# A change to a kernel

A Trainium2 kernel in raw Bass. Each change is traced through the code before it is run; then its result is given, and at the end why.

## The kernel

This version passes the check below. Parts that the changes do not touch are left out, as marked.

~~~python
from contextlib import ExitStack
import concourse.bass as bass
from concourse import mybir
P = 128
TILES = 8
SLOTS = 4
GROUP = P * TILES
WIN = 2 * P
F32 = mybir.dt.float32
BF16 = mybir.dt.bfloat16
FP8 = mybir.dt.float8e4
I32 = mybir.dt.int32
ALU = mybir.AluOpType
ACT = mybir.ActivationFunctionType
AX = mybir.AxisListType.X
HOPS = 10
START = 4
HC2 = 64
ALPHA = 0.1
EPS = 1e-5
CAP = 32
# ... lines 22 to 28 stand in the diff
    E = src.shape[0]
    DE = edge_attr.shape[1]
    H = W2.shape[0]
    KS = D + DE
    NB = -(-N // P)
    NFULL = N // P
    NREST = N - NFULL * P
    GFULL = E // GROUP
    EREST = E - GFULL * GROUP
    TP = EREST // TILES
    NG = -(-E // GROUP)
    NG += -NG % SLOTS
    WINDOWS = -(-NB // 2)
    HALF = TILES // 2
    HC = H + 1
    assert EREST % TILES == 0 and sum(NSRC) == NB and NB % 7 == 0
    NGRP = -(-NB // QB4)
    NSB = NB + 1
    SLOTW = NGRP * NSB
    NBATCH = len(NSRC)
    FIRST_TILE = [sum(NTILE[:b]) for b in range(NBATCH)]
    G_COLS = [n * P // 4 for n in NSRC]
    BATCH_COLS = [g + n * P // 2 for g, n in zip(G_COLS, NTILE)]
    BATCH_AT = [sum(BATCH_COLS[:b]) for b in range(NBATCH)]
    ROW_COLS = sum(BATCH_COLS)
    KEYS = 2 * NB
    ctx = ExitStack()
    with ctx:
        def sb(name, shape, dt=F32):
            return ctx.enter_context(nc.sbuf_tensor(name, shape, dt))
        def pb(name, shape, dt=F32):
            return ctx.enter_context(nc.psum_tensor(name, shape, dt))
        sems_by_name = {}
        def sem(name):
            if name not in sems_by_name:
                sems_by_name[name] = ctx.enter_context(nc.semaphore(name))
            return sems_by_name[name]
        def stage():
            held, names = ExitStack(), {}
            def local(name):
                if name not in names:
                    names[name] = held.enter_context(nc.semaphore(name))
                return names[name]
            return held, local
        src_i = sb("src_i", [P, NG + SLOTS, TILES], I32)
        dst_f = sb("dst_f", [P, NG + SLOTS, TILES])
        wslot = sb("wslot", [P, SLOTW])
        wgt = wslot[:, 0:(NG + 1) * TILES].rearrange("p (g k) -> p g k", k=TILES)
        base0 = sb("base0", [P, NG + 1])
        base = sb("base", [P, NG + 1])
        base_blk = sb("base_blk", [1, NG + 1], I32)
        sweep0 = sb("sweep0", [P, 1])
        near = sb("near", [P, 1])
        sorted_ok = sb("sorted_ok", [P, 1])
        sweeps_i = sb("sweeps_i", [1, 2], I32)
        idx_ov = sb("idx_ov", [P, NGRP], I32)
        idx_now = sb("idx_now", [P, OVR], I32)
        ov_rows = sb("ov_rows", [P, OVR, D])
        xc_raw = sb("xc", [P, (NB + 1) * D])
        xc = xc_raw[:, 0:NB * D].rearrange("p (b f) -> p b f", f=D)
        f01_raw = sb("f01", [P, NGRP * QB4 * D])
        f01 = f01_raw[:, 0:NB * D].rearrange("p (b f) -> p b f", f=D)
        indeg = sb("indeg", [P, NB])
        outdeg = sb("outdeg", [P, NB])
        TMP_COLS = max(NB * D, 2 * 2 * HALF * P + 2 * HALF * P + HALF * (3 * H + 1) + 2 * P)
        A_TMP = (NB + 1) * HC
        A_HOT = A_TMP + TMP_COLS
        A_PARTS = A_HOT + SLOTS * TILES * WIN // 2
        A_MSG = A_PARTS + SLOTS * TILES * 3 * D // 2
        A_END = 30144
        assert A_MSG + SLOTS * TILES * D <= A_END
        arena = sb("arena", [P, A_END])
        def part(at, n, dt=F32):
            return arena[:, at:at + n] if dt == F32 else arena[:, at:at + n].bitcast(dt)
        acc = part(0, A_TMP)
        tmp_raw = part(A_TMP, TMP_COLS)
        tmp = tmp_raw[:, 0:NB * D].rearrange("p (b f) -> p b f", f=D)
        onehot_b = part(A_HOT, SLOTS * TILES * WIN // 2, BF16).rearrange("p (u k n) -> p u k n", u=SLOTS, k=TILES)
        parts48 = part(A_PARTS, SLOTS * TILES * 3 * D // 2, BF16).rearrange("p (u k f) -> p u k f", u=SLOTS, k=TILES)
        msg = part(A_MSG, SLOTS * TILES * D).rearrange("p (u k f) -> p u k f", u=SLOTS, k=TILES)
        work = part(A_HOT, SLOTS * TILES * WIN // 2)
        idx = sb("idx", [P, SLOTS, TILES], I32)
        lol = sb("lol", [P, SLOTS, TILES])
# ... lines 112 to 119 stand in the diff
        row_i = sb("row_i", [P, 1], I32)
        row = sb("row", [P, 1])
        ident = sb("ident", [P, P])
        ones = sb("ones", [P, P])
        banks = pb("banks", [P, 8, 512])
        ps = [banks[:, 2 * i:2 * i + 2, :] for i in range(3)]
        psT, ps1, ps2 = ps[1][:, 0, :], ps[1][:, 1, :], ps[2][:, 0, :]
        degrees = banks[:, 6, 0:NB]
        table = nc.dram_tensor("node_table", (NB * P, D), F32).ap()
        table_v = table.rearrange("(p b) f -> p b f", p=P)
        gs = nc.dram_tensor("onehots", (NGRP * P, ROW_COLS), F32).ap()
        def clear(sems, gathers=()):
            for s in gathers:
                nc.gpsimd.dma_reset(range(s.num, s.num + 1))
            if gathers:
                nc.all_engine_barrier()
            for s in [*sems, *gathers]:
                nc.sync.sem_clear(s)
            nc.all_engine_barrier()
        def onehots(to, which):
            return nc.vector.tensor_tensor(to, iota[:, 0:to.shape[2]].unsqueeze(1).broadcast_to(to.shape),
                                           which.unsqueeze(2).broadcast_to(to.shape), ALU.is_equal)
        def slot_sems(name):
            return [sem(f"{name}{u}") for u in range(SLOTS)]
        def load_nodes(eng, to, frm, done):
            n = 0
            eng.dma_start(to[:, 0:NFULL, :], frm[0:NFULL * P, :].rearrange("(b p) f -> p b f", p=P)).then_inc(done, 16)
            n += 16
            if NREST:
                eng.dma_start(to[0:NREST, NFULL, :], frm[NFULL * P:N, :]).then_inc(done, 16)
                n += 16
            return n
        i_zero, i_src, i_x, i_dst, i_wgt, i_const, i_chk, i_iota = (
            sem(n) for n in ("prep_zeroed", "src_in", "x_in", "dst_in", "wgt_in", "prep_const",
                             "prep_check", "prep_iota"))
        i_step, i_sum, i_tab = sem("prep_step"), sem("prep_sum"), sem("table_stored")
        with nc.Block() as block:
            dst_i = acc[:, 0:(NG + 1) * TILES].bitcast(I32).rearrange("p (g k) -> p g k", k=TILES)
            first_i = work[:, 2048:2048 + NG + 1].bitcast(I32)
            first_f = work[:, 3072:3072 + NG + 1]
            chk = sb("chk", [P, 8])
# ... lines 161 to 180 left out
            def _(dve):
# ... lines 182 to 204 left out
                link(nc.vector.tensor_tensor(off, dst_f[:, 0:NG + 1, :], base0[:, :].unsqueeze(2).broadcast_to([P, NG + 1, TILES]), ALU.subtract))
# ... lines 206 to 217 left out
                link(nc.vector.tensor_tensor(rise, base0[:, 1:NG], base0[:, 0:NG - 1], ALU.subtract))
# ... lines 219 to 231 left out
                link(nc.vector.memset(f01_raw[:, NB * D:NGRP * QB4 * D], 0.0))
# ... lines 233 to 236 left out
                link(nc.vector.tensor_copy(src_lo[:, :, :], lo_i))
                link(nc.vector.memset(src_hi[:, GFULL:NG + 1, :], -1.0))
                for g, p in ((slice(0, GFULL), P), (slice(GFULL, GFULL + 1), TP)):
                    if p and (g.stop > g.start):
                        link(nc.vector.tensor_tensor(src_hi[0:p, g, :], src_i[0:p, g, :], src_lo[0:p, g, :], ALU.subtract))
                        link(nc.vector.tensor_scalar(src_hi[0:p, g, :], src_hi[0:p, g, :], 1.0 / P, None, ALU.mult))
                        link(nc.vector.scalar_tensor_tensor(src_i[0:p, g, :], src_lo[0:p, g, :], float(NB), src_hi[0:p, g, :], ALU.mult, ALU.add))
# ... lines 244 to 268 left out
        with nc.Block() as block:
            @block.sync
            def _(sp):
# ... lines 272 to 281 left out
                for to, frm in ((b2_r, b2), (b3_r, b3), (l2b_r, L2_b), (l3b_r, L3_b), (gam_r, gamma), (bet_r, beta)):
                    sp.dma_start(to[:, :], frm.rearrange("(a f) -> a f", a=1).broadcast_to([P, frm.shape[0]])).then_inc(par, 16)
# ... lines 284 to 290 left out
            def _(dve):
# ... lines 292 to 305 left out
                b2_top = b2_r[0:32, :].bitcast(BF16).rearrange("p (f two) -> p f two", two=2)[:, :, 1]
                rest, chosen = b2_rest[:, 0:H], b2_rest[:, H:2 * H]
                rest_top = b2_rest[:, 0:H].bitcast(BF16).rearrange("p (f two) -> p f two", two=2)[:, :, 1]
                for c in range(3):
                    link(nc.vector.tensor_scalar(b2_row[:, c:c + 1], row[0:32, :], float(c), None, ALU.is_equal))
                link(nc.vector.tensor_tensor(rest, b2_r[0:32, :], b2_top, ALU.subtract))
                link(nc.vector.tensor_scalar(chosen, b2_top, b2_row[:, 0:1], None, ALU.mult))
                link(nc.vector.scalar_tensor_tensor(chosen, rest_top, b2_row[:, 1:2], chosen, ALU.mult, ALU.add))
                link(nc.vector.tensor_tensor(rest, rest, rest_top, ALU.subtract))
                link(nc.vector.scalar_tensor_tensor(chosen, rest, b2_row[:, 2:3], chosen, ALU.mult, ALU.add))
                link(nc.vector.tensor_copy(b2_parts[:, :].rearrange("p (k f) -> p k f", k=HALF), chosen.unsqueeze(1).broadcast_to([32, HALF, H])))
# ... lines 317 to 335 left out
        with nc.Block() as block:
            @block.vector
            def _(dve):
# ... lines 339 to 344 left out
                link(nc.vector.tensor_tensor(off, dst_f[:, 0:NG, :], base0[:, 0:NG].unsqueeze(2).broadcast_to(all_slots), ALU.subtract))
                link(nc.vector.tensor_scalar(upper, off, float(P) - 0.5, None, ALU.is_gt))
                link(nc.vector.scalar_tensor_tensor(key, upper, float(NB), src_hi[:, 0:NG, :], ALU.mult, ALU.add))
                link(nc.vector.scalar_tensor_tensor(off, upper, -float(P), off, ALU.mult, ALU.add))
                link(nc.vector.scalar_tensor_tensor(v, src_hi[:, 0:NG, :], float(P), src_lo[:, 0:NG, :], ALU.mult, ALU.add))
# ... lines 350 to 356 left out
        with nc.Block() as block:
            ranks = [banks[:, 2 * u:2 * u + 2, :] for u in range(2)]
            totals = [banks[:, 4 + u, 0:KEYS] for u in range(2)]
            @block.gpsimd
            def _(pool):
                with pool.Fori(0, NG // 2) as t:
# ... lines 363 to 373 left out
            def _(pe):
                pe.sem_inc(carried_in, 1)
                with pe.Fori(0, NG // 2) as t:
# ... lines 377 to 391 left out
            def _(act):
                with act.Fori(0, NG // 2) as t:
# ... lines 394 to 409 left out
            def _(dve):
                dve.sem_inc(ranked, START)
                dve.sem_inc(read_out, 2)
                with dve.Fori(0, NG // 2) as t:
# ... lines 414 to 430 left out
        with nc.Block() as block:
            over, over_up, over_low, k_low, k_up = temp[0:5]
            per_group = banks[:, 0:4, 0:NG]
            def each_slot(v):
                return v.unsqueeze(2).broadcast_to(all_slots)
            @block.vector
            def _(dve):
# ... lines 438 to 444 left out
                link(nc.vector.tensor_tensor(over_low, over, over_up, ALU.subtract))
# ... lines 446 to 457 left out
                link(nc.vector.tensor_tensor(c_tmp[:, 1:NG], base0[:, 1:NG], base0[:, 0:NG - 1], ALU.subtract))
# ... lines 459 to 474 left out
                link(nc.vector.tensor_tensor(k_up, k_up, k_low, ALU.subtract))
                link(nc.vector.tensor_tensor(k_up, k_up, upper, ALU.mult))
                link(nc.vector.tensor_tensor(k_low, k_low, k_up, ALU.add))
                link(nc.vector.tensor_tensor(k_low, k_low, rk, ALU.subtract))
# ... lines 479 to 481 left out
                link(nc.vector.tensor_scalar(k_up, src_hi[:, 0:NG, :], -1.0, float(NB), ALU.mult, ALU.add))
                link(nc.vector.tensor_tensor(k_up, k_up, over, ALU.mult))
                link(nc.vector.tensor_tensor(src_tile, src_hi[:, 0:NG, :], k_up, ALU.add))
# ... lines 485 to 488 left out
                link(nc.vector.tensor_scalar(chk_rank[0:1, 0:1], banks[0:1, 4, 1:2], 0.5, None, ALU.is_lt))
                link(nc.vector.tensor_tensor(sweeps_i[:, 1:2], chk_rank[0:1, 0:1], sorted_ok[0:1, 0:1], ALU.mult))
            @block.tensor
            def _(pe):
# ... lines 493 to 498 left out
                nc.tensor.matmul(banks[:, 4, 0:2], ones[:, :], chk_rank[:, 0:2], start=True, stop=True).then_inc(k_flag, 1)
# ... lines 500 to 504 left out
        def aggregate_block(weighted):
# ... lines 506 to 511 left out
            with nc.Block() as block:
                def at(t, j):
                    return t * TG + j, j % SLOTS, t * (TG // SLOTS) + j // SLOTS
                @block.scalar
                def _(act):
                    def set_indices(t, j):
                        l, u, n = at(t, j)
# ... lines 519 to 522 left out
                    with act.Fori(0, turns) as t:
                        for j in range(TG):
                            set_indices(t, j + SLOTS - 1)
                            l, u, n = at(t, j)
# ... lines 527 to 534 left out
                def _(pool):
                    def claim(t, j):
                        l, u, n = at(t, j)
# ... lines 538 to 540 left out
                    def gather(u, k):
                        pool.indirect_dma_start(
                            out=msg[:, u, k, :], out_offset=None, in_=table,
                            in_offset=bass.IndirectOffsetOnAxis(ap=idx[:, u, k:k + 1], axis=0),
                        ).then_inc(gathered[u], 16)
                    with pool.Fori(0, turns) as t:
                        for j in range(TG):
                            claim(t, j)
                            for k in range(TILES):
                                gather(j % SLOTS, k)
                @block.vector
                def _(dve):
# ... lines 553 to 558 left out
                    def make_onehots(t, j):
                        l, u, n = at(t, j)
                        g = l
                        dve.wait_ge(summed[u], n + 1)
                        nc.vector.tensor_scalar(dloc[:, u, :], dst_f[:, bass.ds(g, 1), :].rearrange("p a k -> p (a k)"),
                                                base[:, bass.ds(g, 1)], None, ALU.subtract).then_inc(step, 1)
# ... lines 565 to 568 left out
                    def add_sums(t, j):
                        l, u, n = at(t, j)
# ... lines 571 to 577 left out
                    with dve.Fori(0, turns) as t:
                        for j in range(TG):
                            l, u, n = at(t, j)
                            make_onehots(t, j + 1)
                            if weighted:
                                dve.wait_ge(gathered[u], n * (16 * TILES) + 16 * TILES)
                                nc.vector.tensor_tensor(msg[:, u, :, :], msg[:, u, :, :], wl[:, u, :].unsqueeze(2).broadcast_to([P, TILES, D]),
# ... lines 585 to 588 left out
                            nc.vector.tensor_tensor(msg[:, u, :, :], msg[:, u, :, :], parts48[:, u, :, 0:D], ALU.subtract).then_inc(rest, 1)
                            dve.wait_ge(middle, l + 1)
                            nc.vector.tensor_tensor(parts48[:, u, :, 2 * D:3 * D], msg[:, u, :, :], parts48[:, u, :, D:2 * D],
                                                    ALU.subtract).then_inc(parts_ready, 1)
# ... lines 593 to 595 left out
                def _(pe):
# ... lines 597 to 599 left out
                    with pe.Fori(0, turns) as t:
                        for j in range(TG):
                            l, u, n = at(t, j)
# ... lines 603 to 611 left out
        def aggregate_all(weighted):
            with nc.Fori(0, sweeps):
                aggregate_block(weighted)
        def count_sources():
# ... lines 616 to 618 left out
            with nc.Block() as block:
                @block.vector
                def _(dve):
                    nc.vector.memset(outdeg[:, :], 0.0).then_inc(step, 1)
                    dve.sem_inc(counted, 1)
                    with dve.Fori(0, NG) as g:
                        dve.wait_ge(counted, g + 1)
                        onehots(keys[:, :, 0, :], src_lo[:, bass.ds(g, 1), :].rearrange("p a k -> p (a k)"))
                        onehots(keys[:, :, 1, 0:NB], src_hi[:, bass.ds(g, 1), :].rearrange("p a k -> p (a k)")).then_inc(shown, 1)
# ... lines 628 to 631 left out
                def _(pe):
                    with pe.Fori(0, NG) as g:
# ... lines 634 to 640 left out
        accD_raw = arena[:, 0:NGRP * QB4 * D]
# ... lines 642 to 670 left out
        def place_slots():
            held, local = stage()
            slots = part(0, NGRP * QB4 * NSB)
# ... lines 674 to 678 left out
            with nc.Block() as block:
                @block.gpsimd
                def _(pool):
                    with pool.Fori(0, NG // 2) as t:
# ... lines 683 to 692 left out
                def _(dve):
                    def add_slots(g, u):
# ... lines 695 to 698 left out
                        nc.vector.tensor_tensor(here, here, banks[:, u, 0:NSB], ALU.add).then_inc(placed, 1)
# ... lines 700 to 703 left out
                    with dve.Fori(0, NG // 2) as t:
                        for u in range(2):
                            g = t * 2 + u
                            dve.wait_ge(valued, g + 1)
                            nc.vector.tensor_tensor(by_row, iota[:, 0:2 * CAP].unsqueeze(1).broadcast_to([P, TILES, 2 * CAP]),
                                                    slot_row[:, bass.ds(g, 1), :].rearrange("p a k -> p (a k)").unsqueeze(2).broadcast_to([P, TILES, 2 * CAP]),
# ... lines 710 to 713 left out
                            nc.vector.tensor_tensor(values[u], by_row.unsqueeze(2).broadcast_to(shape),
                                                    slot_val[:, bass.ds(g, 1), :, :].rearrange("p a k v -> p (a k) v").unsqueeze(3).broadcast_to(shape),
# ... lines 716 to 720 left out
                def _(pe):
                    pe.sem_inc(summed, 2)
                    with pe.Fori(0, NG // 2) as t:
                        for u in range(2):
# ... lines 725 to 728 left out
                            for k in range(TILES):
                                m = nc.tensor.matmul(banks[:, u, 0:NSB], values[u][:, k, :, :].rearrange("p v n -> p (v n)"), by_tile[u][:, k, :],
# ... lines 731 to 734 left out
            slots_v = slots.rearrange("p (d q s) -> p d q s", q=QB4, s=NSB)
            lo_key, dst_key = part(0, SLOTW), part(SLOTW, SLOTW)
            moved, m_zero, d_step = local("slots_moved"), local("slots_zeroed"), local("decode_step")
            with nc.Block() as block:
                def move(eng, v):
                    n = 0
                    for q in range(QB4):
                        rows = slice(q * CAP, (q + 1) * CAP)
                        for h in range(2):
                            frm = slots_v[(v * 2 + h) * CAP:(v * 2 + h + 1) * CAP, :, :, :]
                            to = plane[v * 2 + h].rearrange("p (d s) -> p d s", s=NSB)[rows, :, :]
# ... lines 746 to 749 left out
                            else:
                                eng.dma_start(to[:, 1:NGRP, :], frm[:, 0:NGRP - 1, QB4 - 1, :]).then_inc(moved, 16)
# ... lines 752 to 760 left out
                def _(dve):
# ... lines 762 to 768 left out
                    dve.wait_ge(moved, 16 * 4 * QB4)
                    a, src_n, dst_n = (plane[i].bitcast(I32) for i in (1, 2, 3))
                    filled = plane[0]
                    link(nc.vector.tensor_tensor(wslot[:, :], plane[2], plane[3], ALU.add))
# ... lines 773 to 783 left out
                    link(nc.vector.tensor_copy(part(28900 + P, NGRP), ov[1]))
# ... lines 785 to 790 left out
            turned = [banks[:, 3 * u:3 * u + 3, :].rearrange("p a n -> p (a n)").bitcast(BF16) for u in range(2)]
            src_hot, turned_done, g_kept, s_hot_p, s_hot_v = (local(f"pack_{n}") for n in ("src_hot", "turned", "g_kept", "s_hot_p", "s_hot_v"))
            sent = [local(f"pack_sent{b}") for b in range(NBATCH)]
# ... lines 794 to 796 left out
            hi_key = part(28900 + P, NGRP)
# ... lines 798 to 800 left out
            def one_hot(eng, to, keys, n):
                shape = [P, n, P]
                return eng.tensor_tensor(to.rearrange("p (t e) -> p t e", e=P), iota[:, 0:P].unsqueeze(1).broadcast_to(shape),
                                         keys.unsqueeze(2).broadcast_to(shape), ALU.is_equal)
            def s_part(b):
                return packed[:, BATCH_AT[b] + G_COLS[b]:BATCH_AT[b] + BATCH_COLS[b]].bitcast(BF16)
            with nc.Block() as block:
                @block.vector
                def _(dve):
                    nc.vector.memset(degrees, 0.0).then_inc(deg_zero, 1)
                    with dve.Fori(0, NGRP) as d:
                        for b in range(NBATCH):
                            dve.wait_ge(turned_done, d * NBATCH + (b + 1))
                            if NTILE[b] > NSRC[b]:
                                nc.vector.tensor_scalar(hi_hot, iota[:, 0:NB], hi_key[:, bass.ds(d, 1)], None, ALU.is_equal)
                            one_hot(nc.vector, hot_src[b % 2][:, 0:NTILE[b] * P], lo_key[:, bass.ds(d * NSB + FIRST_TILE[b], NTILE[b])],
                                    NTILE[b]).then_inc(src_hot, 1)
                            if b >= POOL_S:
                                dve.wait_ge(sent[b], d * 16 + 16)
                                one_hot(nc.vector, s_part(b), dst_key[:, bass.ds(d * NSB + FIRST_TILE[b], NTILE[b])], NTILE[b]).then_inc(s_hot_v, 1)
                    dve.wait_ge(turned_done, NGRP * NBATCH + 2)
                    nc.vector.tensor_copy(outdeg[:, :], degrees)
                @block.gpsimd
                def _(pool):
                    pool.sem_inc(s_hot_p, 1)
                    with pool.Fori(0, NGRP) as d:
# ... lines 827 to 829 left out
                        for b in range(POOL_S):
                            pool.wait_ge(sent[b], d * 16 + 16)
                            pool.sem_inc(sent_seen_p, 1)
                            for i in range(NTILE[b]):
# ... lines 834 to 837 left out
                def _(pe):
# ... lines 839 to 841 left out
                    with pe.Fori(0, NGRP) as d:
                        for b in range(NBATCH):
                            pe.wait_ge(src_hot, d * NBATCH + (b + 1))
                            pe.wait_ge(g_kept, d * NBATCH + (b + 1))
                            for i in range(NSRC[b]):
                                s = FIRST_TILE[b] + i
                                nc.tensor.matmul(degrees[:, s:s + 1], hot_src[b % 2][:, i * P:(i + 1) * P], ones_b[:, 0:1], start=False, stop=True,
                                                 skip_group_check=True)
                            if NTILE[b] > NSRC[b]:
                                nc.tensor.matmul(degrees, hot_src[b % 2][:, NSRC[b] * P:NTILE[b] * P], hi_hot, start=False, stop=True, skip_group_check=True)
                            for i in range(NSRC[b]):
                                m = nc.tensor.transpose(turned[b % 2][:, i * P:(i + 1) * P], hot_src[b % 2][:, i * P:(i + 1) * P], ident_b[:, :])
                            m.then_inc(turned_done, 1)
                @block.scalar
                def _(act):
                    with act.Fori(0, NGRP) as d:
                        for b in range(NBATCH):
                            act.wait_ge(turned_done, d * NBATCH + (b + 3))
                            act.wait_ge(sent[b], d * 16 + 16)
                            act.sem_inc(sent_seen, 1)
                            g_part = packed[:, BATCH_AT[b]:BATCH_AT[b] + G_COLS[b]].bitcast(FP8)
                            for i in range(0, NSRC[b], 8):
                                n = min(8, NSRC[b] - i)
                                m = nc.scalar.copy(g_part[:, i * P:(i + n) * P], turned[b % 2][:, i * P:(i + n) * P], saturate=True)
                            m.then_inc(g_kept, 1)
                @block.sync
                def _(sp):
                    for b in range(NBATCH):
                        sp.sem_inc(sent[b], 16)
                    with sp.Fori(0, NGRP) as d:
                        for b in range(NBATCH):
                            sp.wait_ge(g_kept, d * NBATCH + (b + 3))
                            sp.sem_inc(both_seen, 1)
                            if b < POOL_S:
                                sp.wait_ge(s_hot_p, d * POOL_S + (b + 2))
                            else:
                                sp.wait_ge(s_hot_v, d * (NBATCH - POOL_S) + (b - POOL_S + 1))
                            sp.sem_inc(both_seen, 1)
                            sp.dma_start(gs[bass.ds(d * P, P), BATCH_AT[b]:BATCH_AT[b] + BATCH_COLS[b]],
                                         packed[:, BATCH_AT[b]:BATCH_AT[b] + BATCH_COLS[b]]).then_inc(sent[b], 16)
                    for b in range(NBATCH):
                        sp.wait_ge(sent[b], 16 * NGRP + 16)
            clear([deg_zero, s_picked, sent_seen, sent_seen_p, both_seen, src_hot, turned_done, g_kept, s_hot_p, s_hot_v, *sent])
            held.close()
        XCH = 7
        XBL = NB // XCH
        x_rest = part(4800, 4800)
        group_sum = part(19400, QB4 * D).rearrange("p (q f) -> p q f", q=QB4)
# ... lines 890 to 897 stand in the diff
            held, local = stage()
            x_split = x_raw.bitcast(BF16).rearrange("p (n two) -> p n two", two=2)
            rest_split = x_rest.bitcast(BF16).rearrange("p (n two) -> p n two", two=2)
            x_taken, x_resting, x_ready, x_stored = (local(f"mul_{n}") for n in ("x_taken", "x_rest", "x_ready", "x_stored"))
            folded, slot_seen, ov_seen, g_seen, ov_picked, g_done, s_done, m_done, r_done, lo_done, evac, ov_done = (
                local(f"mul_{n}") for n in ("folded", "slot_seen", "overflow_seen", "gather_seen", "overflow_picked", "gathered", "scattered", "weighted", "rest", "low", "evacuated", "overflow"))
            ring_in = [local(f"mul_ring_in{b}") for b in range(NBATCH)]
            ov_in = [local(f"mul_ov_in{u}") for u in range(OVR)]
            def chunk(c, n=D):
                return slice(c * XBL * D, (c + 1) * XBL * D)
            with nc.Block() as block:
                @block.sync
                def _(sp):
                    def fetch(d, b):
                        sp.dma_start(ring[b], gs[bass.ds(d * P, P), BATCH_AT[b]:BATCH_AT[b] + BATCH_COLS[b]]).then_inc(ring_in[b], 16)
                    for b in range(NBATCH):
                        fetch(0, b)
                    if again:
                        sp.wait_ge(x_taken, XCH)
# ... lines 917 to 923 stand in the diff
                    @block.scalar
                    def _(act):
                        for c in range(XCH):
                            nc.scalar.copy(x_raw[:, chunk(c)], accD_raw[:, chunk(c)]).then_inc(x_taken, 1)
                @block.gpsimd
                def _(pool):
                    for c in range(XCH):
# ... lines 931 to 943 stand in the diff
                                    pool.wait_ge(ov_done, t * OVR + (i + 1))
                                    nc.gpsimd.tensor_copy(idx_now[:, i:i + 1], idx_ov[:, bass.ds(t * OVR + i, 1)]).then_inc(ov_picked, 1)
                                    pool.wait_ge(ov_picked, t * OVR + (i + 1))
                                    pool.sem_inc(ov_seen, 1)
                                    pool.indirect_dma_start(
# ... lines 949 to 954 stand in the diff
                        here = accD_raw[:, bass.ds(d * (QB4 * D), QB4 * D)].rearrange("p (q f) -> p q f", q=QB4)
                        start = frm[:, bass.ds(d * (QB4 * D), QB4 * D)].rearrange("p (q f) -> p q f", q=QB4)
                        dve.wait_ge(folded, d + 1)
                        nc.vector.tensor_reduce(group_sum, banks[:, 4:8, 0:3 * D].rearrange("p q (c f) -> p q f c", c=3), AX, ALU.add).then_inc(evac, 1)
                        dve.wait_ge(evac, d + 2)
                        nc.vector.tensor_tensor(here, start, group_sum, ALU.add).then_inc(folded, 1)
                    for c in range(XCH):
                        if again:
                            dve.wait_ge(x_taken, c + 1)
                        nc.vector.tensor_tensor(x_rest[:, chunk(c)], x_raw[:, chunk(c)], x_split[:, chunk(c), 1], ALU.subtract).then_inc(x_resting, 1)
# ... lines 965 to 986 stand in the diff
                                dve.wait_ge(m_done, n + 3)
# ... lines 988 to 1000 stand in the diff
                    def gather(d, b):
                        pe.wait_ge(ring_in[b], d * 16 + 16)
                        pe.wait_ge(m_done, d * NBATCH + (b + 1))
                        pe.sem_inc(g_seen, 1)
                        hot = ring[b][:, 0:G_COLS[b]].bitcast(FP8)
                        half = NSRC[b] // 2
                        for i in range(NSRC[b]):
                            s = FIRST_TILE[b] + i
                            if i == 0 or s % XBL == 0:
                                pe.wait_ge(x_ready, s // XBL + 1)
                            cols = slice(s * D, (s + 1) * D)
                            to = banks[:, 2 * (b % 2) + i // half, i % half * D:(i % half + 1) * D]
# ... lines 1013 to 1019 stand in the diff
                        if b == 0:
                            pe.wait_ge(evac, d + 1)
                        hot = ring[b][:, G_COLS[b]:BATCH_COLS[b]].bitcast(BF16)
# ... lines 1023 to 1042 stand in the diff
            with nc.If(fast_ok == 1):
                spmm(x_raw, accD_raw, False)
            with nc.Else():
                aggregate_all(False)
        start_hop()
        with nc.If(fast_ok == 1):
            place_slots()
            with nc.Block() as block:
                @block.vector
                def _(dve):
                    nc.vector.tensor_copy(accD, fcur)
                    nc.vector.memset(accD_raw[:, NB * D:NGRP * QB4 * D], 0.0)
            with nc.Fori(0, HOPS):
                spmm(xc_raw, f01_raw, True)
            with nc.Block() as block:
                @block.vector
                def _(dve):
                    nc.vector.tensor_copy(fcur, accD)
        with nc.Else():
            with nc.Fori(0, HOPS):
                aggregate_all(True)
                end_hop()
            count_sources()
        x_again, x_in_again = sem("x_again"), sem("x_in_again")
        with nc.Block() as block:
            @block.vector
            def _(dve):
                nc.vector.memset(f01[:, NB - 1, :], 0.0).then_inc(x_again, 1)
                nc.vector.memset(acc[:, :], 0.0)
                nc.vector.memset(wslot[:, :], 1.0)
            @block.sync
            def _(sp):
                sp.wait_ge(x_again, 1)
                load_nodes(sp, f01, x, x_in_again)
                sp.wait_ge(x_in_again, 32 if NREST else 16)
        s1 = sb("ln_sum", [P, NB])
        s2 = sb("ln_var", [P, NB])
        def layernorm(x, y, to):
            step, sq, rt = sem("ln_step"), sem("ln_squared"), sem("ln_root")
            with nc.Block() as block:
                @block.vector
                def _(dve):
# ... lines 1085 to 1093 left out
                    link(nc.vector.tensor_tensor(to, to, s1[:, :].unsqueeze(2).broadcast_to(wide), ALU.subtract))
# ... lines 1095 to 1099 left out
                    link(nc.vector.tensor_tensor(to, to, s2[:, :].unsqueeze(2).broadcast_to(wide), ALU.mult))
# ... lines 1101 to 1119 left out
        AT = SLOTS * TILES * KS
        HT = AT + SLOTS * TILES * DE
        rows = f01_raw[:, 0:AT].rearrange("p (u k f) -> p u k f", u=SLOTS, k=TILES)
        attr = f01_raw[:, AT:HT].rearrange("p (u k f) -> p u k f", u=SLOTS, k=TILES)
        xwin = f01_raw[:, HT:HT + SLOTS * 2 * D].rearrange("p (u h f) -> p u h f", u=SLOTS, h=2)
        HOT_COLS = SLOTS * TILES * WIN
        hot = part(A_TMP, HOT_COLS).rearrange("p (u k n) -> p u k n", u=SLOTS, k=TILES)
        hot_half = part(A_TMP, HOT_COLS, BF16).rearrange("p (u k n two) -> p u k n two", u=SLOTS, k=TILES, two=2)
# ... lines 1128 to 1132 left out
        assert T_AT + 8 * HQ + 2 * HALF * HC <= A_END and HT + SLOTS * 2 * D <= NGRP * QB4 * D
        psH = banks[:, 5, :].bitcast(BF16)
        totals = [banks[:, 0:2, 0:HC], banks[:, 6:8, 0:HC]]
# ... lines 1136 to 1151 left out
        with nc.Fori(0, sweeps):
            with nc.Block() as block:
                @block.sync
                def _(sp):
# ... lines 1156 to 1161 left out
                    with sp.Fori(1, NT - 1) as t:
# ... lines 1163 to 1175 left out
                def _(pool):
                    with pool.Fori(0, NT) as t:
                        for u in range(SLOTS):
# ... lines 1179 to 1181 left out
                            for k in range(TILES):
                                pool.indirect_dma_start(
                                    out=rows[:, u, k, 0:D], out_offset=None, in_=table,
# ... lines 1185 to 1187 left out
                def _(act):
# ... lines 1189 to 1198 left out
                    with act.Fori(0, NG // TG) as t:
# ... lines 1200 to 1223 left out
                def _(dve):
# ... lines 1225 to 1233 left out
                    def make_onehots(g, u):
                        dve.wait_ge(summed_q, g * 2 + (SUMMED - 6))
                        nc.vector.tensor_scalar(dloc[:, u, :], dst_f[:, bass.ds(g, 1), :].rearrange("p a k -> p (a k)"),
                                                base[:, bass.ds(g, 1)], None, ALU.subtract).then_inc(window_step, 1)
# ... lines 1238 to 1240 left out
                        onehots(hot[:, u, 0:HALF, :], dloc[:, u, 0:HALF])
                        onehots(hot[:, u, HALF:TILES, :], dloc[:, u, HALF:TILES]).then_inc(hot_ready, 1)
                    make_onehots(0, 0)
                    with dve.Fori(0, NG // TG) as t:
                        for i in range(QB + 4):
                            if i < QB and i % 2 == 0:
# ... lines 1247 to 1249 left out
                                nc.vector.tensor_copy(rows[:, u, :, D:KS], attr[:, u, :, :]).then_inc(attr_placed, 1)
# ... lines 1251 to 1259 left out
                def _(pe):
# ... lines 1261 to 1265 left out
                    with pe.Fori(0, NG // TG) as t:
                        for i in range(QB + 4):
# ... lines 1268 to 1281 left out
                            if 1 <= i <= QB:
# ... lines 1283 to 1292 left out
                                for k in range(HALF):
                                    m = nc.tensor.transpose(psT[0:KS, k * P:(k + 1) * P], rows[:, u, k0 + k, :], ident[:, :])
# ... lines 1295 to 1305 left out
                            if 4 <= i:
# ... lines 1307 to 1311 left out
                                for k in range(HALF):
                                    for h in range(2):
                                        m = nc.tensor.matmul(totals[g % 2][:, h, :], hot[:, u, k0 + k, h * P:(h + 1) * P], h2[:, j, k, :],
# ... lines 1315 to 1321 left out
        def node_linear(width, frm, weight, to):
# ... lines 1323 to 1327 left out
            def turns(eng, turn):
                if TURNS > 2:
                    with eng.Fori(0, TURNS // 2 - 1) as h:
                        turn(h * 2, 0, True)
                        turn(h * 2 + 1, 1, True)
                turn(TURNS - 2, 0, True)
                turn(TURNS - 1, 1, False)
            with nc.Block() as block:
                @block.vector
                def _(dve):
                    def turn(c, v, more):
                        if more:
                            dve.wait_ge(turned, c + 1)
                            dve.sem_inc(carried, 1)
                            nc.vector.tensor_copy(stage, frm((c + 1) * CH, CH)).then_inc(staged, 1)
                        dve.wait_ge(mapped, c + 3)
                        dve.sem_inc(carried, 1)
                        nc.vector.tensor_copy(to(c * CH, CH), ps[0][:, v, 0:CH * D].rearrange("p (c f) -> p c f", c=CH)).then_inc(placed, 1)
                    nc.vector.tensor_copy(stage, frm(0, CH)).then_inc(staged, 1)
                    turns(dve, turn)
                @block.tensor
                def _(pe):
# ... lines 1350 to 1354 left out
                    def turn(c, v, more):
                        if more:
                            pe.wait_ge(staged, c + 2)
                            pe.wait_ge(kept, c + 1)
                            transposes(1 - v)
                        pe.wait_ge(kept, c + 2)
                        pe.wait_ge(placed, c + 1)
                        for b in range(CH):
                            m = nc.tensor.matmul(ps[0][:, v, b * D:(b + 1) * D], stageT[v][:, b * P:(b + 1) * P], weight[:, :], start=True, stop=True)
                        m.then_inc(mapped, 1)
# ... lines 1365 to 1369 left out
                    turns(pe, turn)
                @block.scalar
                def _(act):
                    def turn(c, v, more):
                        act.wait_ge(turned, c + 1)
                        act.wait_ge(mapped, c + 1)
                        m = nc.scalar.copy(stageT[v][:, 0:F * P], ps[1 + v][0:width, 0, 0:F * P])
                        if CH > F:
                            m = nc.scalar.copy(stageT[v][:, F * P:CH * P], ps[1 + v][0:width, 1, 0:(CH - F) * P])
                        m.then_inc(kept, 1)
                    turns(act, turn)
            clear([staged, turned, kept, mapped, placed, carried, carried_pe])
        wide = [P, NB, D]
        def steps(body):
            step, asked, rooted = sem("steps_step"), sem("steps_asked"), sem("steps_rooted")
            roots = []
            with nc.Block() as block:
# ... lines 1387 to 1400 left out
                def _(act):
                    for i, (at, v) in enumerate(roots):
                        act.wait_ge(asked, i + 1)
                        act.wait_ge(step, at)
# ... lines 1405 to 1411 left out
        def over(v):
            return v.unsqueeze(2).broadcast_to(wide)
        def along(v):
            return v.unsqueeze(1).broadcast_to(wide)
# ... lines 1416 to 1424 left out
        def l2_in(link, root):
# ... lines 1426 to 1428 left out
            link(nc.vector.memset(acc[:, 0:NGRP * QB4 * D], 0.0))
# ... lines 1430 to 1448 left out
        def l3_in(link, root):
# ... lines 1450 to 1453 left out
            link(nc.vector.memset(acc[:, NB * D:NGRP * QB4 * D], 0.0))
# ... lines 1455 to 1469 left out
        def bn_var(link, root):
            link(nc.vector.tensor_scalar(fsum[:, :], ps[0][:, 0, 0:D], 1.0 / N, None, ALU.mult))
            link(nc.vector.tensor_tensor(accD, accD, along(fsum[:, :]), ALU.subtract))
# ... lines 1473 to 1512 left out
~~~

## The check

Each version is built for the chip and then run in the instruction-level simulator with its race detector on. The run must end, and the outputs must be finite and agree with the reference within bounds. A version can fail by a data race, a semaphore race, a deadlock, NaN or inf, wrong values, a read of memory that it has not written, or a refusal by the build. The simulator fills memory that was never written with NaN and refuses most reads of bytes that still belong to an earlier tile.

## Change 1, to the kernel above

~~~diff
--- before.py
+++ after.py
@@ -22,7 +22,7 @@
 QB4 = P // CAP
 NSRC = (18, 16, 16, 16, 16, 16)
 NTILE = (18, 16, 16, 16, 16, 17)
-OVR = 5
+OVR = 4
 def build(nc, x, src, dst, edge_attr, edge_weight, W1, b1, W2, b2, W3, b3, L2_W, L2_b,
           L3_W, L3_b, gamma, beta, out):
     N, D = x.shape
@@ -112,8 +112,8 @@
         hil = sb("hil", [P, SLOTS, TILES])
         dloc = sb("dloc", [P, SLOTS, TILES])
         wl = sb("wl", [P, SLOTS, TILES])
-        src_lo = sb("src_lo", [P, NG + 1, TILES])
-        src_hi = sb("src_hi", [P, NG + 1, TILES])
+        src_parts = sb("src_parts", [P, 2 * (NG + 1) * TILES])
+        src_lo, src_hi = (src_parts[:, i * (NG + 1) * TILES:(i + 1) * (NG + 1) * TILES].rearrange("p (g k) -> p g k", k=TILES) for i in range(2))
         valid = sb("valid", [P, 1])
         iota_i = sb("iota_i", [P, WIN], I32)
         iota = sb("iota", [P, WIN])
@@ -890,8 +890,12 @@
         x_low = part(9600, 2400, BF16)
         RING_AT, MP_AT = 19776, 12000
         MT = max(NTILE)
-        mp = part(MP_AT, 3 * 3 * MT * D).rearrange("p (r c t f) -> p r c t f", r=3, c=3, t=MT)
-        mp_b = part(MP_AT, 3 * 3 * MT * D, BF16).rearrange("p (r c t f two) -> p r c t f two", r=3, c=3, t=MT, two=2)
+        MPC = 3 * MT * D
+        mp_raw = [part(MP_AT + r * MPC, MPC) for r in range(3)] + [src_parts[:, 0:MPC]]
+        mp = [m.rearrange("p (c t f) -> p c t f", c=3, t=MT) for m in mp_raw]
+        mp_b = [m.bitcast(BF16).rearrange("p (c t f two) -> p c t f two", c=3, t=MT, two=2) for m in mp_raw]
+        AHEAD = 3
+        SLOTS_M = len(mp)
         ring = [part(RING_AT + b * max(BATCH_COLS), BATCH_COLS[b]) for b in range(NBATCH)]
         assert MP_AT + 3 * 3 * MT * D <= RING_AT and RING_AT + NBATCH * max(BATCH_COLS) <= A_END
         def spmm(x_raw, frm, again):
@@ -917,7 +921,7 @@
                         sp.dma_start(table_v, xc_raw[:, 0:NB * D].rearrange("p (b f) -> p b f", f=D)).then_inc(x_stored, 16)
                     with sp.Fori(1, NGRP) as d:
                         for b in range(NBATCH):
-                            sp.wait_ge(s_done, d * NBATCH + (b - NBATCH + 1 + 3))
+                            sp.wait_ge(s_done, d * NBATCH + (b - NBATCH + 1 + SLOTS_M))
                             sp.sem_inc(slot_seen, 1)
                             fetch(d, b)
                 if again:
@@ -931,13 +935,14 @@
                         pool.wait_ge(x_resting, c + 1)
                         nc.gpsimd.tensor_tensor(x_low[:, chunk(c)], x_rest[:, chunk(c)], rest_split[:, chunk(c), 1], ALU.subtract).then_inc(x_ready, 1)
                     pool.sem_inc(ov_done, OVR)
-                    with pool.Fori(0, NGRP // OVR) as t:
-                        for i in range(OVR):
+                    def turn(t, count):
+                        for i in range(count):
                             for b in range(NBATCH):
                                 n = t * (OVR * NBATCH) + (i * NBATCH + b)
+                                r = (i * NBATCH + b) % SLOTS_M
                                 pool.wait_ge(r_done, n + 1)
-                                nc.gpsimd.tensor_tensor(mp[:, b % 3, 2, 0:NTILE[b], :], mp[:, b % 3, 1, 0:NTILE[b], :],
-                                                        mp_b[:, b % 3, 1, 0:NTILE[b], :, 1], ALU.subtract).then_inc(lo_done, 1)
+                                nc.gpsimd.tensor_tensor(mp[r][:, 2, 0:NTILE[b], :], mp[r][:, 1, 0:NTILE[b], :],
+                                                        mp_b[r][:, 1, 0:NTILE[b], :, 1], ALU.subtract).then_inc(lo_done, 1)
                                 if b == 2:
                                     if again:
                                         pool.wait_ge(x_stored, 16)
@@ -949,6 +954,9 @@
                                         out=ov_rows[:, i, :], out_offset=None, in_=table,
                                         in_offset=bass.IndirectOffsetOnAxis(ap=idx_now[:, i:i + 1], axis=0),
                                     ).then_inc(ov_in[i], 16)
+                    with pool.Fori(0, NGRP // OVR) as t:
+                        turn(t, OVR)
+                    turn(NGRP // OVR, NGRP % OVR)
                 @block.vector
                 def _(dve):
                     def evacuate(d):
@@ -965,22 +973,22 @@
                     dve.sem_inc(evac, 1)
                     dve.sem_inc(folded, 1)
                     dve.sem_inc(m_done, 2)
-                    def turn(t, first):
-                        for i in range(OVR):
+                    def turn(t, first, count):
+                        for i in range(count):
                             d = t * OVR + i
                             for b in range(NBATCH):
                                 n = d * NBATCH + b
-                                r, g, e = b % 3, NSRC[b], NTILE[b]
+                                r, g, e = (i * NBATCH + b) % SLOTS_M, NSRC[b], NTILE[b]
                                 half = g // 2
                                 shape = [P, 2, half, D]
                                 at = d * NSB + FIRST_TILE[b]
                                 dve.wait_ge(s_done, n + 1)
                                 if e > g:
                                     dve.wait_ge(ov_in[i], t * 16 + 16)
-                                    nc.vector.tensor_tensor(mp[:, r, 0, g, :], ov_rows[:, i, :], wslot[:, bass.ds(at + g, 1)].broadcast_to([P, D]),
+                                    nc.vector.tensor_tensor(mp[r][:, 0, g, :], ov_rows[:, i, :], wslot[:, bass.ds(at + g, 1)].broadcast_to([P, D]),
                                                             ALU.mult).then_inc(ov_done, 1)
                                 dve.wait_ge(g_done, n + 1)
-                                nc.vector.tensor_tensor(mp[:, r, 0, 0:g, :].rearrange("p (h t) f -> p h t f", h=2),
+                                nc.vector.tensor_tensor(mp[r][:, 0, 0:g, :].rearrange("p (h t) f -> p h t f", h=2),
                                                         banks[:, 2 * (b % 2):2 * (b % 2) + 2, 0:half * D].rearrange("p h (t f) -> p h t f", f=D),
                                                         wslot[:, bass.ds(at, g)].rearrange("p (h t) -> p h t", h=2).unsqueeze(3).broadcast_to(shape),
                                                         ALU.mult).then_inc(m_done, 1)
@@ -988,13 +996,14 @@
                                 if e > g:
                                     dve.wait_ge(ov_done, d + (1 + OVR))
                                 if b == 1 and not (first and i == 0):
-                                    dve.wait_ge(s_done, d * NBATCH + 3)
+                                    dve.wait_ge(s_done, d * NBATCH + SLOTS_M)
                                     evacuate(d - 1)
-                                nc.vector.tensor_tensor(mp[:, r, 1, 0:e, :], mp[:, r, 0, 0:e, :], mp_b[:, r, 0, 0:e, :, 1], ALU.subtract).then_inc(r_done, 1)
-                    turn(0, True)
+                                nc.vector.tensor_tensor(mp[r][:, 1, 0:e, :], mp[r][:, 0, 0:e, :], mp_b[r][:, 0, 0:e, :, 1], ALU.subtract).then_inc(r_done, 1)
+                    turn(0, True, OVR)
                     with dve.Fori(1, NGRP // OVR) as t:
-                        turn(t, False)
-                    dve.wait_ge(s_done, NGRP * NBATCH + 3)
+                        turn(t, False, OVR)
+                    turn(NGRP // OVR, False, NGRP % OVR)
+                    dve.wait_ge(s_done, NGRP * NBATCH + SLOTS_M)
                     evacuate(NGRP - 1)
                 @block.tensor
                 def _(pe):
@@ -1013,7 +1022,7 @@
                             for c, x_part in enumerate((x_split[:, cols, 1], rest_split[:, cols, 1], x_low[:, cols])):
                                 m = nc.tensor.matmul(to, hot[:, i * P:(i + 1) * P], x_part, start=c == 0, stop=c == 2)
                         m.then_inc(g_done, 1)
-                    def scatter(d, b):
+                    def scatter(d, b, r):
                         n = d * NBATCH + b
                         pe.wait_ge(r_done, n + 1)
                         pe.wait_ge(lo_done, n + 1)
@@ -1023,20 +1032,22 @@
                         for i in range(NTILE[b]):
                             for q in range(QB4):
                                 rows = slice(q * CAP, (q + 1) * CAP)
-                                m = nc.tensor.matmul(banks[:, 4 + q, 0:3 * D], hot[rows, i * P:(i + 1) * P], mp_b[rows, b % 3, :, i, :, 1],
+                                m = nc.tensor.matmul(banks[:, 4 + q, 0:3 * D], hot[rows, i * P:(i + 1) * P], mp_b[r][rows, :, i, :, 1],
                                                      start=b == 0 and i == 0, stop=b == NBATCH - 1 and i == NTILE[b] - 1)
                         m.then_inc(s_done, 1)
-                    pe.sem_inc(s_done, 3)
-                    gather(0, 0)
-                    gather(0, 1)
-                    with pe.Fori(0, NGRP - 1) as d:
-                        for b in range(NBATCH):
-                            gather(d + (b + 2) // NBATCH, (b + 2) % NBATCH)
-                            scatter(d, b)
+                    pe.sem_inc(s_done, SLOTS_M)
+                    for b in range(AHEAD):
+                        gather(0, b)
+                    with pe.Fori(0, NGRP // 2) as h:
+                        for i in range(2):
+                            d = h * 2 + i
+                            for b in range(NBATCH):
+                                gather(d + (b + AHEAD) // NBATCH, (b + AHEAD) % NBATCH)
+                                scatter(d, b, (i * NBATCH + b) % SLOTS_M)
                     for b in range(NBATCH):
-                        if b + 2 < NBATCH:
-                            gather(NGRP - 1, b + 2)
-                        scatter(NGRP - 1, b)
+                        if b + AHEAD < NBATCH:
+                            gather(NGRP - 1, b + AHEAD)
+                        scatter(NGRP - 1, b, b % SLOTS_M)
             clear([x_taken, x_resting, x_ready, x_stored, folded, slot_seen, ov_seen, g_seen, ov_picked, g_done, s_done, m_done, r_done, lo_done, evac, ov_done, *ring_in], ov_in)
             held.close()
         def aggregate_counted(x_raw):
~~~

### Trace

1. Hunks in order.
 - `OVR` 5 to 4, which resizes `idx_now`, `ov_rows` and `ov_in`.
 - `src_lo` and `src_hi` become views of one tensor, `src_parts`.
 - `mp` and `mp_b` become lists of four slots. Three are in the arena and the fourth is `src_parts[:, 0:MPC]`. `AHEAD = 3`, `SLOTS_M = 4`.
 - Sync: the `s_done` offset goes from 3 to 4.
 - Pool: a `turn` function with slot `r`, plus a tail turn after the loop.
 - Vector: slot formula, evacuation offset 4, tail turn.
 - Tensor: `scatter` takes `r`, `s_done` is preset to 4, three gathers run ahead, and the loop is unrolled by two groups.

2. Sizes. `sum(NSRC)` is 18 + 5*16 = 98, so NB = 98, `NGRP` = 25, `NSB` = 99. `x_rest` is 4800 columns and `accD_raw` has 100*D, which suggests D = 48. With it, `MP_AT + 3*3*MT*D` = 12000 + 7776 = 19776 = `RING_AT`. `MPC` = 3*18*48 = 2592 columns. The three arena slots are 12000..14592, 14592..17184 and 17184..19776, so they touch the ring without overlap.

3. Does the fourth slot fit in `src_parts`? Its width is 2*(NG+1)*8, so NG must be at least 161. E is not printed. CAP = 32 edges per source-tile and destination-block pair, and 98*98 = 9604 pairs, fit E near 200000 (average 20.8). That gives 196 groups, which `-NG % SLOTS` leaves at 196, and 3152 columns, above 2592. This is inferred from the constants, so it stays a small uncertainty. SBUF total: the merged tensor has the bytes of the two old ones, and `ov_rows` shrinks.

4. Who reads `src_lo` or `src_hi` after the slot has overwritten them? Printed readers are the preparation blocks and `count_sources`. The preparation blocks end before `start_hop()`. `count_sources()` stands in the `nc.Else()` of `fast_ok`, where no hop runs `spmm`. On the fast branch `place_slots()` finishes before the first `spmm`, and degrees come from its `degrees` bank. The later `aggregate_counted` picks `spmm` under `fast_ok == 1`, otherwise `aggregate_all`, so the slow path keeps its source data intact. The index lines of `aggregate_block` and the edge stage (519-522 among them) are left out. Printed preparation code builds `src_i` as `src_lo*NB + src_hi`, a separate tensor that stays intact.

5. Do the three engines agree on the slot? Take n = 6d + b.
 - Vector and Pool use `(i * NBATCH + b) % SLOTS_M` with d = 4t + i. The dropped part is 24t, a multiple of 4, so r = n % 4.
 - Tensor uses d = 2h + i, dropping 12h, also a multiple of 4.
 - The last group uses `b % SLOTS_M` with d = 24. 144 % 4 = 0, so it matches.
 
 Example: d = 7, b = 5, n = 47. Vector has t = 1, i = 3: 23 % 4 = 3. Tensor has i = 1: 11 % 4 = 3. Both equal 47 % 4.

6. Trip counts. Pool runs t = 0..5 (24 groups), then `turn(6, 1)` does d = 24. Vector runs t = 0, then 1..5, then `turn(6, False, 1)`. Tensor runs h = 0..11, giving d = 0..23. At d = 23, b = 5 it gathers (24, 2). The tail gathers (24, 3), (24, 4) and (24, 5), then all six scatters are complete. Since 25 is odd, `NGRP // 2` loses nothing.

7. Can a gather three ahead overwrite a PSUM pair not yet consumed? Gather n waits `m_done >= n + 1`. With the preset 2, that means n - 1 products are done, through product n-2. Gather n uses banks `2*(n%2)` and the next, whose last user was n-2. For n = 2 the wait is 3, so product 0 has read banks 0 and 1. For n = 3 the wait is 4, so product 1 has read banks 2 and 3. The increment sits on the product instruction itself, so it marks completion. PSUM did not need a third pair, because the wait still bounds the depth.

8. Slot reuse. Product n waits `s_done >= n + 1`; preset 4 means scatter n-4 is complete. Product 4 waits 5, so scatter 0 is done with slot 0. Scatter n-4 itself waited on `r_done` and `lo_done`, so Vector's residual and Pool's low part in that slot are finished too. Pool's write for n follows `r_done >= n + 1`, which sits behind that same wait.

9. Does the deeper order close a cycle? Tensor places gather n+3 before scatter n. Gather n+3 needs product n+1. Product n+1 needs gather n+1, issued earlier, and scatter n-3, issued earlier. At b = 1, Vector issues product 6d+1 and then waits `s_done >= 6d + 4`, which is scatter 6d-1. Before that scatter stands gather 6d+2, needing `m_done >= 6d + 3`, that is products through 6d. These are done. Scatter 6d-1 needs `r_done` 6d, already reached. Then `evacuate(d - 1)` raises `evac` to d+1, the value scatter (d, 0) awaits. Gather 6d+3, in front of it, needs product 6d+1, issued before the evacuation. For d = 1: scatter 5 is behind gather 8, which needs `m_done` 9 = 2 + products 0..6. No cycle.

10. Evacuation banks. Vector reads banks 4..7 only when scatter 6d-1 is complete, and scatter (d, 0) is held by `evac`. Concurrent gathers write banks 0..3. The last wait, 150 + 4 = 154, equals the preset plus 150 scatters.

11. Ring. `fetch(d, b)` waits `6d + b - 1`; with preset 4 this means scatter (d-1, b) is done. At d = 1, b = 0 the value is 5, one scatter. Does gather (1, 2), ahead of scatter 5, need a fetch that cannot go? It needs scatter 2, which is earlier. No increment of `ring_in[b]` can precede the gather's wait for its predecessor, since `s_done` follows that wait.

12. Overflow slots. Pool waits `ov_done >= d + 1` with preset 4, so at d = 4 product 0 has consumed slot 0, and Vector had waited on its full 16. `ov_picked` orders the index copy before the DMA. In the tail `ov_in[0]` must reach 6*16 + 16 = 112, seven gathers at d = 0, 4, ..., 24. `idx_ov` column 24 exists. Vector's own wait `d + 1 + 4` matches d+1 products.

13. Never-written bytes and operands. Slot 3 has component 0 written for 0:g, and column g by the overflow product, before the residual reads 0:e. Components 1 and 2 follow before the scatter. The scatter operand keeps its [32, 3, 48] shape with row strips at 32-partition starts, and the four strips write different banks 4 + q. Pool still touches SBUF only.

14. Weighing. No printed line yields a race, cycle or stale slot. The riskiest access is the fourth slot over the source arrays, closed by `count_sources()` standing in the `Else` of `fast_ok` and by `place_slots()` preceding `spmm`. What remains is an unseen later reader, or an unseen check on `OVR` or the edge count. The forecast is that the version passes.

Verdict before the run: it passes the check (chance of passing: 85 in 100).

### Result

The version failed with a data race.

~~~text
RaceCondition: Single-core race (core 0)
WRITE(arena) without proper synchronization with prior op WRITE(arena) which is Pool instruction #4924, but this WRITE is only synchronized with Pool instructions through #4923.
Prior Instruction I-2061 :  PL TensorTensor wait:S[mul_rest]>=R[Pool_tmp_2058] out=[dt.float32@arena_set+18912:[[30144, 128], [1, 864]]] in=[dt.float32@arena_set+18048:[[30144, 128], [1, 864]], dt.bfloat16@arena_set+36097:[[60288, 128], [2, 864]]] op=AluOpType.subtract  update:S[mul_low]++1
Current Instruction I-2257 : DVE TensorReduce wait:S[mul_folded]>=1 out=[dt.float32@arena_set+19400:[[30144, 128], [1, 192]]] in=[dt.float32@banks_set+2048:[[4096, 128], [512, 4], [1, 48], [48, 3]]] op=AluOpType.add axis=AxisListType.X  update:S[mul_evacuated]++1
~~~

## Trying a fix

Pool's prior write covers arena columns 18912 to 19776: component 2 of slot 2, which starts at 12000 + 2*2592 = 17184. The current Vector reduction writes `group_sum`, columns 19400 to 19592, inside it. Under `b % 3`, slot 2 served b = 2 and 5, so at b = 1 it was idle. The changed line `r = (i * NBATCH + b) % SLOTS_M` gives product 6 slot 2. At d = 1, b = 1 the `s_done` wait covers only scatters through 5, so `evacuate(0)` can overwrite low parts that scatter 6 needs; every odd d repeats this. Waiting for scatter 6 would deadlock, since it needs `evac`. Giving `group_sum` separate columns avoids the overlap. `ring[1]` fills 1536 of its 1728-column stride, leaving 23040 to 23232: exactly the required 192, without more SBUF.

~~~diff
--- before.py
+++ after.py
@@ -887,5 +887,5 @@
         XBL = NB // XCH
         x_rest = part(4800, 4800)
-        group_sum = part(19400, QB4 * D).rearrange("p (q f) -> p q f", q=QB4)
+        group_sum = part(19776 + max(BATCH_COLS) + BATCH_COLS[1], QB4 * D).rearrange("p (q f) -> p q f", q=QB4)
         x_low = part(9600, 2400, BF16)
         RING_AT, MP_AT = 19776, 12000
~~~

The new columns lie outside all four product slots and outside every ring fetch, whose destination ends after `BATCH_COLS[b]` columns. The reduction keeps its `folded` wait and the addition its `evac` wait, so no semaphore count changes. The gap fits exactly. Remaining risks are an unprinted array kept there during `spmm`, or a later reader of `src_parts` that this race hid. Both seem unlikely, so a pass is expected. Chance of passing: 84 in 100.

The patched version passed the check.

The run confirms that moving `group_sum` ends the race and shows no second fault; the patched version was not run on a chip. It cures the fault: the reduction now writes columns that no product slot and no ring fetch uses. No wait is added, and four slots and three gathers ahead stay. It gives up only the spare columns behind `ring[1]`; those behind `ring[2]`, `ring[3]` or `ring[4]` are equally wide.

## Why change 1 failed

Scratch laid over a buffer slot is safe only while that slot is dead. Before the change, `dve.wait_ge(s_done, d * NBATCH + 3)` ensured that the slot's last scatter was done, and its next low part waited on `r_done`, which Vector raised after the evacuation.

A chip would likely compute wrong sums (not run): the Trainium skill's page "Trainium Architecture — The Big Picture" says engines synchronise only through semaphores and calls such unsynchronised access a real hazard.

The trace in hindsight. No step visited `group_sum = part(19400, QB4 * D)`, printed just above the changed `mp` lines. Step 2 checked the arena slots only against the ring. Step 10 examined what `evacuate` reads, banks 4..7, and ignored where it writes. Step 8 assumed that only product, residual and low part write a slot, so its reuse argument was incomplete. Step 14's "No printed line yields a race, cycle or stale slot" was therefore false.

Step 5's formula would have shown the fault: n = 6 maps to slot 2, while `evacuate(0)` runs at n = 7. Step 9 already had the further fact that `evac` holds scatter (d, 0) until the reduce is done, which rules out a later evacuation as the remedy. The patched version leaves the slot formula of step 5 and the waits of steps 7 and 9 as they were.

To carry over. When a change alters the rotation of buffers carved from a shared arena, list every other view on the same columns, unchanged ones included, and check, from each of its writes to the last read of what was written, which slot is live under the new formula.
